# A change to a kernel

A Trainium2 kernel in Tile. Each change is traced through the code before it is run; then its result is given, and at the end why.

## The inputs

From the reference program:

~~~python
kernel_name = 'mk_adj_ffn_d1_adj_512_3b07e3'
def setup_inputs(seed: int = 0):
    np.random.seed(seed)
    _w = jnp.asarray
    def _rec_inputs():
        import jax
        import jax.numpy as jnp
        _gk = jax.random.key(seed)
        x = -0.0005207 + 1.001 * jax.random.normal(jax.random.fold_in(_gk, 1), (4096, 512), jnp.float32)
        _w = (1.0 + jnp.arange(4096, dtype=jnp.float32)) ** -0.5
        _w = _w / _w.mean()
        _pij = jnp.clip(0.00390625 * _w[:, None] * _w[None, :], 0.0, 1.0)
        _a = jax.random.uniform(jax.random.fold_in(_gk, 2), (4096, 4096)) < _pij
        _af = _a.astype(jnp.float32)
        adj = _af
        return x, adj
    x, adj = _rec_inputs()
    def _L0_gnn_setup():
        import jax, jax.numpy as jnp
        import numpy as np
        N = 4096
        INPUT_DIM = 512
        KEY_DIM = 64
        OUT_DIM = 512
        N_HEADS = 8
        IDENTITY_BIAS = 0.01
        MASK_VAL = 1e+16
        def _xavier(key, shape, gain=np.sqrt(2.0)):
            std = gain * np.sqrt(2.0 / (shape[-2] + shape[-1]))
            return jax.random.normal(key, shape, dtype=jnp.float32) * np.float32(std)
        key = jax.random.key(seed)
        kx, ka, kk, kq, kv, ko = jax.random.split(key, 6)
        node_matrix = jax.random.normal(kx, (N, INPUT_DIM), dtype=jnp.float32)
        adjacency_matrix = jax.random.bernoulli(ka, 0.01, (N, N)).astype(jnp.float32)
        Wks = _xavier(kk, (N_HEADS, INPUT_DIM, KEY_DIM))
        Wqs = _xavier(kq, (N_HEADS, INPUT_DIM, KEY_DIM))
        Wvs = _xavier(kv, (N_HEADS, INPUT_DIM, KEY_DIM))
        Wo = _xavier(ko, (N_HEADS, KEY_DIM, OUT_DIM))
        return {'node_matrix': node_matrix, 'adjacency_matrix': adjacency_matrix, 'Wks': Wks, 'Wqs': Wqs, 'Wvs': Wvs, 'Wo': Wo}
    _L0_gnn_all = _L0_gnn_setup()
    _L0_gnn_in = {k: v for k, v in _L0_gnn_all.items() if k in ('Wks', 'Wqs', 'Wvs', 'Wo', )}
    del _L0_gnn_all
    def _L0_ffn_setup():
        import jax, jax.numpy as jnp
        import numpy as np
        B, T, D = (4, 2048, 512)
        E, H, K = (8, 512, 2)
        key = jax.random.key(seed)
        ks = jax.random.split(key, 8)
        s_in = 1.0 / np.sqrt(D)
        s_h = 1.0 / np.sqrt(H)
        return {'x': jax.random.normal(ks[0], (B, T, D), dtype=jnp.float32), 'Wg': jax.random.uniform(ks[1], (D, E), jnp.float32, -s_in, s_in), 'bg': jax.random.uniform(ks[2], (E,), jnp.float32, -s_in, s_in), 'W1': jax.random.uniform(ks[3], (E, D, H), jnp.float32, -s_in, s_in), 'b1': jax.random.uniform(ks[4], (E, H), jnp.float32, -s_in, s_in), 'W2': jax.random.uniform(ks[5], (E, H, H), jnp.float32, -s_h, s_h), 'b2': jax.random.uniform(ks[6], (E, H), jnp.float32, -s_h, s_h)}
    _L0_ffn_all = _L0_ffn_setup()
    _L0_ffn_in = {k: v for k, v in _L0_ffn_all.items() if k in ('Wg', 'bg', 'W1', 'b1', 'W2', 'b2', )}
    del _L0_ffn_all
    return {
        "x": x,
        "adj": adj,
        "L0_gnn_Wks": _L0_gnn_in["Wks"],
        "L0_gnn_Wqs": _L0_gnn_in["Wqs"],
        "L0_gnn_Wvs": _L0_gnn_in["Wvs"],
        "L0_gnn_Wo": _L0_gnn_in["Wo"],
        "L0_ffn_Wg": _L0_ffn_in["Wg"],
        "L0_ffn_bg": _L0_ffn_in["bg"],
        "L0_ffn_W1": _L0_ffn_in["W1"],
        "L0_ffn_b1": _L0_ffn_in["b1"],
        "L0_ffn_W2": _L0_ffn_in["W2"],
        "L0_ffn_b2": _L0_ffn_in["b2"],
    }
~~~

## The kernel

This version passes the check below. Parts that the changes do not touch are left out, as marked.

~~~python
from contextlib import ExitStack
import concourse.bass as bass
import concourse.tile as tile
from concourse import mybir
from concourse.bass import ts
from concourse.masks import make_identity
from concourse._compat import with_exitstack
F32 = mybir.dt.float32
BF16 = mybir.dt.bfloat16
I32 = mybir.dt.int32
U16 = mybir.dt.uint16
F16 = mybir.dt.float16
AF = mybir.ActivationFunctionType
ALU = mybir.AluOpType
AX = mybir.AxisListType
PSUM = bass.MemoryType.PSUM
DRAM = bass.MemoryType.DRAM
P = 128
EPS = 1e-5
IDENTITY_BIAS = 0.01
# ... lines 21 to 29 stand in the diff
@with_exitstack
def kernel_body(
    ctx: ExitStack,
# ... lines 33 to 46 left out
):
    nc = tc.nc
    dram = ctx.enter_context(tc.tile_pool(name="dram", bufs=1, space=DRAM))
    flag_d = dram.tile([1, 1], I32, name="flag_d")
    fast(tc, dram, flag_d, x, adj, Wks, Wqs, Wvs, Wo, Wg, bg, W1, b1, W2, b2, out)
    with tc.tile_pool(name="flag", bufs=1) as fp:
        flag = fp.tile([1, 1], I32, name="flag")
        nc.sync.dma_start(out=flag, in_=flag_d)
        bad = nc.values_load(
            flag[:, 0:1], min_val=0, max_val=1,
            skip_runtime_bounds_check_because="a sum of comparisons, at most 1",
# ... lines 58 to 63 left out
def _fast(ctx, tc, dram, flag_d, x, adj, Wks, Wqs, Wvs, Wo, Wg, bg, W1, b1, W2, b2, out):
    nc = tc.nc
    N, D = x.shape
    H, _, KD = Wks.shape
    E, _, HID = W1.shape
    DC = D // P
    HC = HID // P
    NT = N // P
    TB = 512
    TPB = TB // P
    NP = H * KD // P
    HD = H * KD
# ... lines 76 to 82 stand in the diff
    NB = (2 * N + E * (P - 1)) // P
    W = D + 4
    ctx.enter_context(tc.manual_schedule())
    kv_d = dram.tile([N + 1, KVW], I32, name="kv_d")
    q_d = dram.tile([P, NP, N], F32, name="q_d")
    xs_d = dram.tile([E * R + P, W], F32, name="xs_d")
    const = ctx.enter_context(tc.tile_pool(name="const", bufs=1))
    ident = const.tile([P, P], F32, name="ident")
    make_identity(nc, ident)
    eye = const.tile([P, P], F32, name="eye")
    nc.vector.tensor_scalar_mul(eye, ident, float(EYE_GAIN))
    eps = const.tile([P, 1], F32, name="eps")
    nc.vector.memset(eps, EPS)
    bits = const.tile([P, NW, 16], U16, name="bits")
    for k in range(16):
        nc.vector.memset(bits[:, :, k], 1 << k)
    below = const.tile([P, P], BF16, name="below")
# ... lines 100 to 104 left out
    ones = const.tile([P, P], BF16, name="ones")
    nc.vector.memset(ones, 1.0)
    own_words = const.tile([P, NT, NW], U16, name="own_words")
    idx = []
    for g in range(NT // GL):
# ... lines 110 to 118 stand in the diff
    nc.vector.memset(count, 0.0)
    start_e = const.tile([P, E], F32, name="start_e")
    nc.gpsimd.iota(start_e, pattern=[[R, E]], base=0, channel_multiplier=0,
                   allow_small_or_imprecise_dtypes=True)
    before = const.tile([P, E, E], F32, name="before")
# ... lines 124 to 126 left out
    blank = const.tile([P, W], F32, name="blank")
    nc.vector.memset(blank, 0.0)
    nc.gpsimd.iota(blank[:, D : D + 1].bitcast(I32), pattern=[[0, 1]], base=N,
                   channel_multiplier=1)
    def places(g, ind, lp, psp, ptag):
        t0 = g * GL
        F = [P, GL, NT]
# ... lines 134 to 136 left out
        hold = {}
        def wide(a):
            return a.unsqueeze(2).to_broadcast(F)
# ... lines 140 to 181 left out
        def outer():
            rank, shift, base = hold["rank"], hold["shift"], hold["base"]
            place = lp.tile([P, GL, NT], F32, tag="place", name=f"place_{g}")
            part = lp.tile([P, GL, NT], F32, tag="part", name=f"part_{g}")
# ... lines 186 to 216 left out
    def group_lists(g, rp, ohp, psp, ptag):
        T = max(sum(ROOM[g * GL + t]) for t in range(GL))
        B2 = NT // 2
        hold = {"oh": {}}
# ... lines 221 to 242 left out
        def quads(b2):
            if b2 == 0:
                hold["ps"] = psp.tile([P, P], F32, tag=ptag, name=f"list_{g}")
            oh = hold["oh"].pop(b2)
            for k in range(2):
                for t in range(GL):
                    nc.tensor.matmul(
# ... lines 250 to 252 left out
                        skip_group_check=True,
                    )
        def copy():
            l = rp.tile([P, P], F32, tag="l", name=f"l_{g}")
            nc.scalar.copy(l, hold["ps"])
            hold["l"] = l
# ... lines 259 to 273 left out
    with ExitStack() as s1:
        adjp = s1.enter_context(tc.tile_pool(name="adj", bufs=7))
        wp = s1.enter_context(tc.tile_pool(name="wqkv", bufs=1))
        work = s1.enter_context(tc.tile_pool(name="p1", bufs=2))
        lp = s1.enter_context(tc.tile_pool(name="places", bufs=1))
        ohp = s1.enter_context(tc.tile_pool(name="oh", bufs=5))
        rp = s1.enter_context(tc.tile_pool(name="rr", bufs=1))
        ps_t = s1.enter_context(tc.tile_pool(name="ps1t", bufs=1, space=PSUM))
        ps_m = s1.enter_context(tc.tile_pool(name="ps1m", bufs=2, space=PSUM))
        ps_w = s1.enter_context(tc.tile_pool(name="ps1w", bufs=1, space=PSUM))
# ... lines 284 to 309 left out
        def stats(i):
            st = work.tile([P, nc.vector.BN_STATS_DIM], F32, tag="stats", name=f"st_{i}")
# ... lines 312 to 317 left out
        def norm(i):
            mv, rstd = mvs.pop(i)
            nc.vector.reciprocal(rstd, rstd)
            xns[i] = work.tile([P, D], F32, tag="xn", name=f"xn_{i}")
            nc.vector.tensor_scalar(
                xns[i], xts.pop(i), mv[:, 0:1], rstd, op0=ALU.subtract, op1=ALU.mult
            )
        turning = {}
        def turn_x(i, part):
            b, t = divmod(i, TPB)
            if part == 0:
                turning[i] = ps_t.tile([P, DC, P], F32, tag="pt", name=f"pt_{i}")
            pt = turning[i]
# ... lines 331 to 367 left out
        words = wp.tile([P, NT, NT, NW], U16, name="words")
        count2 = wp.tile([P, P, 2], F16, name="count2")
        nc.gpsimd.iota(count2, pattern=[[1, P], [0, 2]], base=0, channel_multiplier=0,
                       allow_small_or_imprecise_dtypes=True)
        val_f = wp.tile([P, GL, 2, NT // 2], F32, name="val_f")
        nc.gpsimd.iota(val_f, pattern=[[0, GL], [0, 2], [P, NT // 2]], base=1,
                       channel_multiplier=1, allow_small_or_imprecise_dtypes=True)
        val = wp.tile([P, GL * NT], F16, name="val")
# ... lines 376 to 384 left out
        for g in range(NT // GL):
            rm = lp.tile([P, GL, 3], F32, name=f"room{g}")
            for t in range(GL):
# ... lines 388 to 393 stand in the diff
        inds, wst = {}, {}
        def masks(h):
            a = ats.pop(h).bitcast(BF16)
# ... lines 397 to 402 left out
            wst[h] = work.tile([P, 512], F32, tag="ws", name=f"ws_{h}")
            nc.scalar.copy(wst[h], pwd)
        def turn_masks(h):
# ... lines 406 to 408 left out
            ws = wst.pop(h)
            pt = ps_w.tile([P, 4, GL, 32], F32, tag="wT", name=f"pwt_{h}")
            for m in range(4):
                nc.tensor.transpose(
                    pt[:, m].rearrange("p t w -> p (t w)"), ws[:, ts(m, P)], ident
                )
            b0 = 4 * c
            nc.scalar.copy(words[:, b0 : b0 + 4, g * GL : (g + 1) * GL, :], pt[:, :, :, :NW])
            nc.vector.tensor_single_scalar(
                inds[g][:, :, :, b0 : b0 + 4].rearrange("p t h b -> p b t h"),
                pt[:, :, :, NW : NW + 2], 0.0, op=ALU.is_gt,
            )
            if c == g:
# ... lines 422 to 425 left out
                nc.scalar.copy(
                    own_words[:, g * GL : (g + 1) * GL, :],
                    words.rearrange("p b i w -> p (b i) w")[
                        :, o0 : o0 + (GL - 1) * (NT + 1) + 1 : NT + 1, :
                    ],
                )
# ... lines 432 to 438 stand in the diff
                    ].bitcast(I32),
                )
        jobs = {}
        def job(n, f, *args):
            jobs.setdefault(n, []).append(lambda: f(*args))
        begins = [0]
        for i in range(NT):
            begins.append(begins[-1] + (2 * DC if i < TPB else 3 * DC))
            s = begins[i]
            if i + 1 < NT:
                job(s + 5, turn_x, i + 1, 0)
                job(s + 6, turn_x, i + 1, 1)
            if i + 2 < NT:
                job(s, stats, i + 2)
                job(s + 3, norm, i + 2)
                job(s + 4, load_x, i + 3)
        for h in range(NHC):
            s = 5 + 5 * h
            job(s, masks, h)
            job(s + 1, load_a, h + 7)
# ... lines 459 to 483 left out
        job(40, extras)
        slot = 0
        def step():
            nonlocal slot
            for f in jobs.pop(slot, []):
                f()
            slot += 1
        def project_q(b, p):
            pq = ps_m.tile([P, TB], F32, tag="mm", name=f"pq_{b}_{p}")
            for c in range(DC):
                step()
                nc.tensor.matmul(
                    pq, w["q"][:, c, ts(p, P)], xTs[b][:, c, :],
                    start=(c == 0), stop=(c == DC - 1),
                )
            qT = work.tile([P, TB], F32, tag="qT", bufs=3, name=f"qT_{b}_{p}")
            nc.scalar.mul(qT, pq, KD ** -0.5)
# ... lines 501 to 507 stand in the diff
                    step()
                    nc.tensor.matmul(
# ... lines 510 to 518 stand in the diff
        for p in range(NP):
            project_q(NT // TPB - 1, p)
        while jobs:
            step()
    tail = ctx.enter_context(tc.tile_pool(name="tail", bufs=1, side="right"))
    wff = ctx.enter_context(tc.tile_pool(name="wff", bufs=1, side="right"))
    w1 = wff.tile([P, E, DC, HID], F32, name="w1")
# ... lines 526 to 580 stand in the diff
            nc.sync.dma_start(out=qs[i], in_=q_d[:, :, ts(i, P)])
        def load_xi(i):
            xs_[i] = mid.tile([P, W], F32, tag="x", bufs=8, name=f"x_{i}")
# ... lines 584 to 730 stand in the diff
                g = group_of[i]
                m = groups[g]
                xi = xs_[i][:, :D]
                nc.vector.tensor_add(xi, xi, hold["py"])
                nc.sync.dma_start(out=out[ts(i, P), :], in_=xi)
                if g not in gst:
                    gst[g] = small.tile([P, 2, 4], F32, tag="mvg", name=f"mvg_{g}")
                k = m.index(i)
# ... lines 739 to 754 stand in the diff
            hold = {}
            def root():
                mv = gst[g]
                var = small.tile([P, 4], F32, tag="var", name=f"var_{g}")
                nc.vector.tensor_scalar_add(var[:, :G], mv[:, 1, :G], EPS)
                half = small.tile([P, 4], I32, tag="half", name=f"half_{g}")
                nc.vector.tensor_single_scalar(
                    half[:, :G], var[:, :G].bitcast(I32), 1, op=ALU.logical_shift_right
                )
                y = small.tile([P, 4], F32, tag="root", name=f"root_{g}")
                nc.vector.tensor_scalar(
                    y[:, :G].bitcast(I32), half[:, :G], -1.0, float(RSQRT_MAGIC),
                    op0=ALU.mult, op1=ALU.add,
                )
                nc.vector.tensor_scalar_mul(var[:, :G], var[:, :G], -0.5)
                for k in range(3):
                    t = small.tile([P, 4], F32, tag="rt", name=f"rt_{g}_{k}")
# ... lines 772 to 782 left out
            def norm(k):
                xi = xs_[m[k]]
                nc.scalar.activation(
                    xi[:, :D], xi[:, :D], AF.Identity, bias=hold["shift"][:, k : k + 1],
                    scale=hold["y"][:, k : k + 1],
                )
                nc.gpsimd.iota(xi[:, D : D + 1].bitcast(I32), pattern=[[0, 1]],
                               base=m[k] * P, channel_multiplier=1)
            def flip(k):
                i = m[k]
                pt = ps_m.tile([P, DC, P], F32, tag="m", name=f"px_{i}")
# ... lines 794 to 809 left out
            def rank():
                l = hold["l"][:, :G]
                F = [P, G, E, E]
                own = l.unsqueeze(3).to_broadcast(F)
# ... lines 814 to 816 left out
                same = small.tile([P, 4, E, E], F32, tag="same", bufs=1, name=f"same_{g}")[:, :G]
# ... lines 818 to 822 left out
            def place():
# ... lines 824 to 826 left out
                upto = small_tile("upto", [5, E], BF16)
# ... lines 828 to 832 left out
            def number_places():
                chosen, upto = hold["chosen"], hold["upto"]
# ... lines 835 to 849 left out
                    hold["slot"] = small.tile(
                        [P, 2, 4], I32, tag="slot_i", bufs=3, name=f"slot_i_{g}"
                    )
# ... lines 853 to 860 left out
                nc.vector.tensor_copy(hold["slot"][:, j, :G], slot[:, j, :G])
# ... lines 862 to 867 left out
            def finish():
# ... lines 869 to 872 left out
                nc.vector.reciprocal(w2_[:, 0, :G], more[:, :G])
# ... lines 874 to 879 left out
            def scatter(k, j):
                nc.gpsimd.memset(tick, 0.0)
                s = nc.gpsimd.indirect_dma_start(
                    out=xs_d,
                    out_offset=bass.IndirectOffsetOnAxis(
                        ap=hold["slot"][:, j, k : k + 1], axis=0
                    ),
                    in_=xs_[m[k]], in_offset=None,
                )
                for t in scatters:
                    tc.declare_no_dep(s.ins, t.ins, reason="other rows")
# ... lines 891 to 904 stand in the diff
            n = reserve(n + 2, 2)
            at(n, number_places)
            at(n + 1, keep_places)
            at(n + 2, lambda: pick(0))
            at(n + 3, lambda: pick(1))
            at(n + 4, weigh)
            at(n + 5, finish)
# ... lines 912 to 920 stand in the diff
            out=wo, in_=Wo.rearrange("h k o -> (h k) o").rearrange("(c p) o -> p c o", p=P)
        )
        S = len(steps)
        issued = 0
        def issue(upto):
            nonlocal issued
# ... lines 927 to 937 stand in the diff
            nonlocal turned
            while turned < min(S, n + 1):
# ... lines 940 to 952 stand in the diff
                    i = steps[n]["i"]
                    load_xi(i)
                    if 2 <= i < 2 + E:
                        nc.sync.dma_start(
                            out=w1[:, i - 2], in_=W1[i - 2].rearrange("(c p) f -> p c f", p=P)
# ... lines 958 to 968 stand in the diff
                w2 = w2p.tile([P, E, HC, D], F32, name="w2")
                for e in range(E):
                    nc.scalar.dma_start(
                        out=w2[:, e], in_=W2[e].rearrange("(c p) f -> p c f", p=P)
                    )
            n += 1
        pn = ps_m.tile([P, E], F32, tag="m", name="pn")
# ... lines 976 to 989 stand in the diff
        nc.vector.tensor_max(badb, fine[:, 1:2], fine[:, 0:1])
        pb = ps_m.tile([P, 1], F32, tag="m", name="pb")
        nc.tensor.matmul(pb, ones, badb, start=True, stop=True)
        bad_i = tail.tile([1, 1], I32, name="bad_i")
        nc.vector.tensor_single_scalar(bad_i, pb[:1], 0.5, op=ALU.is_gt)
        nc.sync.dma_start(out=flag_d, in_=bad_i)
        full = tail.tile([P, NT], F32, name="full")
        nc.gpsimd.iota(full, pattern=[[P, NT]], base=0, channel_multiplier=0,
                       allow_small_or_imprecise_dtypes=True)
        more = tail.tile([P, E, NT], F32, name="more")
        nc.vector.tensor_tensor(
            more, number.unsqueeze(2).to_broadcast([P, E, NT]),
            full.unsqueeze(1).to_broadcast([P, E, NT]), op=ALU.is_gt,
        )
        tiles_e = tail.tile([P, E], F32, name="tiles_e")
        nc.vector.tensor_reduce(tiles_e, more, axis=AX.X, op=ALU.add)
        none = tail.tile([P, E], F32, name="none")
        nc.vector.memset(none, 0.0)
        upto = tail.tile([P, E], F32, name="upto_e")
        nc.vector.tensor_tensor_scan(
            upto, tiles_e, none, initial=0.0, op0=ALU.add, op1=ALU.add
# ... lines 1011 to 1020 left out
        nc.vector.tensor_reduce(expert, past, axis=AX.X, op=ALU.add)
        nc.vector.tensor_mul(past, past, tiles_e.unsqueeze(1).to_broadcast([P, NB, E]))
        first = tail.tile([P, NB], F32, name="first")
        nc.vector.tensor_reduce(first, past, axis=AX.X, op=ALU.add)
# ... lines 1025 to 1042 left out
    for e in range(E):
        last = nc.values_load(
# ... lines 1045 to 1051 left out
    with ExitStack() as s4:
        work = s4.enter_context(tc.tile_pool(name="p4", bufs=2))
        bbp = s4.enter_context(tc.tile_pool(name="bb", bufs=1, side="right"))
        ps_x = s4.enter_context(tc.tile_pool(name="ps_x", bufs=2, space=PSUM))
        ps_h = s4.enter_context(tc.tile_pool(name="ps_h", bufs=2, space=PSUM))
        ps_t = s4.enter_context(tc.tile_pool(name="ps_t", bufs=2, space=PSUM))
        ps_y = s4.enter_context(tc.tile_pool(name="ps_y", bufs=2, space=PSUM))
        bb = bbp.tile([P, 2, E, D], F32, name="bb")
        for k, b_ in enumerate((b1, b2)):
# ... lines 1061 to 1073 left out
        def turn(b):
            pt = ps_x.tile([P, DC, P], F32, tag="x", name=f"pt_e{b}")
# ... lines 1076 to 1095 left out
        def turn_hidden(b):
            pt = ps_t.tile([P, HC, P], F32, tag="t", name=f"pht_{b}")
# ... lines 1098 to 1102 left out
        def second(b):
            py = ps_y.tile([P, D], F32, tag="y", name=f"py_e{b}")
# ... lines 1105 to 1139 left out
def general(ctx, tc, x, adj, Wks, Wqs, Wvs, Wo, Wg, bg, W1, b1, W2, b2, out):
    nc = tc.nc
    N, D = x.shape
    H, _, KD = Wks.shape
    E, _, HID = W1.shape
    DC = D // P
    HC = HID // P
    NT = N // P
    TB = 512
    NTB = N // TB
    TPB = TB // P
    NP = H * KD // P
    QW = 1024
    NQ = N // QW
    GT = 4
    NG = NT // GT
    const = ctx.enter_context(tc.tile_pool(name="const", bufs=1))
    dram = ctx.enter_context(tc.tile_pool(name="dram", bufs=1, space=DRAM))
    ident = const.tile([P, P], F32, name="ident")
# ... lines 1159 to 1177 left out
    def transposed(psum, dst, src, name):
        pt = psum.tile([P, DC, P], F32, tag="pt", name=f"pt_{name}")
# ... lines 1180 to 1182 left out
    with tc.tile_pool(name="kv", bufs=1) as kv:
        kT = kv.tile([P, NP, N], F32, name="kT")
        v = kv.tile([P, NT, H * KD], F32, name="v")
        with tc.tile_pool(name="wqkv", bufs=1) as wp, tc.tile_pool(
            name="p1", bufs=3
        ) as work, tc.tile_pool(name="p1b", bufs=2) as block, tc.tile_pool(
            name="ps1t", bufs=2, space=PSUM
        ) as ps_t, tc.tile_pool(name="ps1", bufs=4, space=PSUM) as ps:
# ... lines 1191 to 1198 left out
            for b in range(NTB):
# ... lines 1200 to 1207 left out
                for p in range(NP):
                    pk = ps.tile([P, TB], F32, tag="mm", name=f"pk_{b}_{p}")
# ... lines 1210 to 1231 left out
        with tc.tile_pool(name="wo", bufs=1) as wop, tc.tile_pool(
            name="adj", bufs=NQ + 1
        ) as adjp, tc.tile_pool(name="sc", bufs=2 * NQ) as scp, tc.tile_pool(
            name="pT", bufs=3
        ) as pTp, tc.tile_pool(name="p2", bufs=2) as work, tc.tile_pool(
            name="p2o", bufs=1
        ) as single, tc.tile_pool(name="small", bufs=3) as small, tc.tile_pool(
            name="ps_s", bufs=2, space=PSUM
        ) as ps_s, tc.tile_pool(name="ps_t", bufs=2, space=PSUM) as ps_t, tc.tile_pool(
            name="ps_o", bufs=1, space=PSUM
        ) as ps_o, tc.tile_pool(name="ps_e", bufs=1, space=PSUM) as ps_e:
            wo = wop.tile([P, NP, D], F32, name="wo")
# ... lines 1244 to 1266 left out
            def scores(i, h):
                pr, r0 = divmod(h * KD, P)
                if h == 0:
                    rinv[i] = work.tile([P, H], F32, tag="rinv", name=f"rinv_{i}")
                s, top = [], None
                for j in range(NQ):
                    pss = ps_s.tile([P, QW], F32, tag="s", name=f"ps_{i}_{h}_{j}")
                    for m in range(QW // 512):
                        nc.tensor.matmul(
                            pss[:, ts(m, 512)],
                            q_in[i][r0 : r0 + KD, pr, :],
                            kT[r0 : r0 + KD, pr, j * QW + m * 512 : j * QW + (m + 1) * 512],
                            start=True, stop=True,
                        )
                    sj = scp.tile([P, QW], F32, tag="s", name=f"s_{i}_{h}_{j}")
                    new = small.tile([P, 1], F32, tag=f"top{j}", name=f"top_{i}_{h}_{j}")
                    nc.vector.tensor_tensor_reduce(
                        out=sj, in0=pss, in1=bias[i][j], scale=1.0,
                        scalar=-3.0e38 if top is None else top,
                        op0=ALU.add, op1=ALU.max, accum_out=new,
                    )
                    top = new
                    s.append(sj)
                neg = small.tile([P, 1], F32, tag="neg", name=f"neg_{i}_{h}")
                nc.vector.tensor_scalar_mul(neg, top, -1.0)
                sums = small.tile([P, NQ], F32, tag="sums", name=f"sums_{i}_{h}")
                for j in range(NQ):
                    nc.scalar.activation(
                        s[j], s[j], AF.Exp, bias=neg, accum_out=sums[:, j : j + 1]
                    )
                total = small.tile([P, 1], F32, tag="total", name=f"total_{i}_{h}")
                nc.vector.reduce_sum(total, sums, axis=AX.X)
                nc.vector.reciprocal(rinv[i][:, h : h + 1], total)
                return s
# ... lines 1301 to 1330 left out
            def project(i, o):
                xt = x_in.pop(i)
                pt = ps_e.tile([P, NP, P], F32, tag="e", name=f"poT_{i}")
                for c in range(NP):
                    nc.tensor.transpose(pt[:, c, :], o[:, ts(c, P)], ident)
                oT = single.tile([P, NP, P], F32, tag="oT", name=f"oT_{i}")
                nc.scalar.copy(oT, pt)
                py = ps_e.tile([P, D], F32, tag="e", name=f"py_{i}")
                for c in range(NP):
                    nc.tensor.matmul(
                        py, oT[:, c, :], wo[:, c, :], start=(c == 0), stop=(c == NP - 1)
                    )
                nc.vector.tensor_add(xt, xt, py)
                nc.gpsimd.dma_start(out=out[ts(i, P), :], in_=xt)
# ... lines 1345 to 1364 left out
    with tc.tile_pool(name="wffn", bufs=1) as wp, tc.tile_pool(name="route", bufs=1) as rp:
# ... lines 1366 to 1385 left out
        before = rp.tile([P, E, E], F32, name="before")
# ... lines 1387 to 1398 left out
        with tc.tile_pool(name="p3", bufs=3) as work, tc.tile_pool(
            name="p3s", bufs=3
        ) as small, tc.tile_pool(name="ps3t", bufs=2, space=PSUM) as ps_t, tc.tile_pool(
            name="ps3", bufs=2, space=PSUM
        ) as ps, tc.tile_pool(name="ps3p", bufs=2, space=PSUM) as ps_p:
# ... lines 1404 to 1425 left out
                same = small.tile([P, E, E], F32, tag="same", name=f"same_{i}")
# ... lines 1427 to 1440 left out
                slot = small.tile([P, 2], F32, tag="slot", name=f"slot_{i}")
# ... lines 1442 to 1475 left out
            full = rp.tile([P, NT], F32, name="full")
# ... lines 1477 to 1487 left out
            upto = rp.tile([P, E], F32, name="upto")
# ... lines 1489 to 1527 left out
        with tc.tile_pool(name="p4", bufs=2) as work, tc.tile_pool(
            name="ps_x", bufs=2, space=PSUM
        ) as ps_x, tc.tile_pool(name="ps_h", bufs=2, space=PSUM) as ps_h, tc.tile_pool(
            name="ps_t", bufs=2, space=PSUM
        ) as ps_t, tc.tile_pool(name="ps_y", bufs=2, space=PSUM) as ps_y:
# ... lines 1533 to 1624 left out
    for i, (shape, dtype) in enumerate(_OUTS):
# ... lines 1626 to 1631 left out
~~~

## The check

Each version is built for the chip and then run in the instruction-level simulator with its race detector on. The run must end, and the outputs must be finite and agree with the reference within bounds. A version can fail by a data race, a semaphore race, a deadlock, NaN or inf, wrong values, a read of memory that it has not written, or a refusal by the build. The simulator fills memory that was never written with NaN and refuses most reads of bytes that still belong to an earlier tile. Tile gives a tile its slot at its first write; tiles of one tag take their slots in the order in which the code first writes them, while other ready work may be reordered; a deadlock over slots is found when the kernel is built.

## Change 1, to the kernel above

~~~diff
--- before.py
+++ after.py
@@ -21,9 +21,9 @@
 MASK_VAL = 1e16
 RSQRT_MAGIC = 0x5F3759DF
 ROOM = [
-    (11, 14, 3), (7, 7, 6), (7, 5, 6), (6, 4, 6), (5, 4, 6), (6, 3, 5), (5, 3, 5), (5, 3, 5),
-    (4, 3, 5), (5, 2, 5), (4, 3, 4), (4, 3, 4), (4, 2, 5), (4, 2, 4), (4, 2, 4), (4, 2, 4),
-    (4, 2, 4), (3, 3, 3), (3, 3, 3), (4, 2, 3), (3, 2, 4), (3, 2, 4), (3, 2, 4), (3, 2, 4),
+    (3, 22, 3), (6, 8, 6), (6, 6, 6), (6, 4, 6), (5, 5, 5), (5, 4, 5), (5, 3, 5), (5, 3, 5),
+    (4, 4, 4), (5, 2, 5), (4, 3, 4), (4, 3, 4), (4, 3, 4), (4, 2, 4), (4, 2, 4), (4, 2, 4),
+    (4, 2, 4), (3, 3, 3), (3, 3, 3), (3, 3, 3), (3, 3, 3), (3, 3, 3), (3, 3, 3), (3, 3, 3),
 ] + [(3, 2, 3)] * 8
 SUM_MIN, SUM_MAX = 1e-20, 1e30
 EYE_GAIN = 1.010050167084168057
@@ -76,7 +76,9 @@
     NW = P // 16
     GL = 4
     CW = 32
-    KVW = 2 * HD + NT * NW // 2
+    VW = KD + 1
+    HV = HD + H * VW
+    KVW = HV + NT * NW // 2
     BIG = 4096.0
     HALF = P // 2
     R = N + P
@@ -110,9 +112,7 @@
         longest = max(sum(ROOM[g * GL + t]) for t in range(GL))
         idx.append(const.tile([P, GL, longest], I32, name=f"idx{g}"))
     over = const.tile([P, NT], F32, name="over")
-    ones_f = const.tile([P, HALF], F32, name="ones_f")
-    nc.vector.memset(ones_f, 1.0)
-    inverses = const.tile([2 * NT, NP * P], F32, name="inverses")
+    inverses = const.tile([P, NT, H], F32, name="inverses")
     wg = const.tile([P, DC, E], F32, name="wg")
     bg_sb = const.tile([P, E], F32, name="bg_sb")
     count = const.tile([P, E], BF16, name="count")
@@ -388,6 +388,9 @@
                 for c in range(3):
                     nc.gpsimd.memset(rm[:, t, c : c + 1], float(P * ROOM[g * GL + t][c]))
             rooms.append(rm)
+        kvrs = [wp.tile([P, HV], F32, name=f"kvr{k}") for k in range(2)]
+        for t in kvrs:
+            nc.gpsimd.memset(t[:, HD:].rearrange("p (h v) -> p h v", v=VW)[:, :, KD:], 1.0)
         zero = wp.tile([1, KVW], I32, name="zero")
         nc.gpsimd.memset(zero, 0)
         nc.gpsimd.dma_start(out=kv_d[0:1, :], in_=zero)
@@ -432,7 +435,7 @@
             if c == NH - 1 and g % 4 == 3:
                 h0 = g // 4 * (NT // 2)
                 nc.scalar.dma_start(
-                    out=kv_d[1:, 2 * HD + h0 * NW // 2 : 2 * HD + (h0 + NT // 2) * NW // 2]
+                    out=kv_d[1:, HV + h0 * NW // 2 : HV + (h0 + NT // 2) * NW // 2]
                     .rearrange("(b p) w -> p b w", p=P),
                     in_=words.rearrange("p b i w -> p b (i w)")[
                         :, :, h0 * NW : (h0 + NT // 2) * NW
@@ -501,7 +504,7 @@
             nc.scalar.dma_start(out=q_d[:, p, ts(b, TB)], in_=qT)
         for i in range(NT):
             b, t = divmod(i, TPB)
-            kvr = work.tile([P, 2 * HD], F32, tag="kvr", name=f"kvr_{i}")
+            kvr = kvrs[i % 2]
             for k, n in enumerate(("k", "v")):
                 pk = ps_m.tile([P, HD], F32, tag="mm", name=f"p{n}_{i}")
                 for c in range(DC):
@@ -510,9 +513,15 @@
                         pk, xTs[b][:, c, ts(t, P)], w[n][:, c, :],
                         start=(c == 0), stop=(c == DC - 1),
                     )
-                nc.scalar.copy(kvr[:, ts(k, HD)], pk)
+                if n == "k":
+                    nc.scalar.copy(kvr[:, :HD], pk)
+                else:
+                    nc.scalar.copy(
+                        kvr[:, HD:].rearrange("p (h v) -> p h v", v=VW)[:, :, :KD],
+                        pk.rearrange("p (h v) -> p h v", v=KD),
+                    )
             nc.scalar.dma_start(
-                out=kv_d[1 + i * P : 1 + (i + 1) * P, : 2 * HD], in_=kvr.bitcast(I32)
+                out=kv_d[1 + i * P : 1 + (i + 1) * P, :HV], in_=kvr.bitcast(I32)
             )
             if b > 0:
                 project_q(b - 1, t)
@@ -526,55 +535,49 @@
     xs_ = {}
     scatters = []
     with ExitStack() as s2:
-        ps_m = s2.enter_context(tc.tile_pool(name="ps_m", bufs=1, space=PSUM))
+        ps_m = s2.enter_context(tc.tile_pool(name="ps_m", bufs=2, space=PSUM))
         ps_o = s2.enter_context(tc.tile_pool(name="ps_o", bufs=1, space=PSUM))
         small = s2.enter_context(tc.tile_pool(name="small", bufs=3, side="right"))
         mid = s2.enter_context(tc.tile_pool(name="mid", bufs=1, side="right"))
         s3 = ExitStack()
-        ps_s = s3.enter_context(tc.tile_pool(name="ps_s", bufs=2, space=PSUM))
-        ps_k = s3.enter_context(tc.tile_pool(name="ps_k", bufs=2, space=PSUM))
-        kvp = s3.enter_context(tc.tile_pool(name="kvp", bufs=9))
+        ps_s = s3.enter_context(tc.tile_pool(name="ps_s", bufs=1, space=PSUM))
+        ps_k = s3.enter_context(tc.tile_pool(name="ps_k", bufs=1, space=PSUM))
+        kvp = s3.enter_context(tc.tile_pool(name="kvp", bufs=13))
         step = s3.enter_context(tc.tile_pool(name="step", bufs=4))
         qp = s3.enter_context(tc.tile_pool(name="qp", bufs=1))
         steps = []
         for i in range(NT):
             ta, tm, tb = ROOM[i]
-            halves = []
-            a_ = [("a", k) for k in range(ta)]
-            b_ = [("b", ta + tm + k) for k in range(tb)]
-            while a_ or b_:
-                if a_:
-                    halves.append(a_.pop(0))
-                if b_:
-                    halves.append(b_.pop(0))
-            order = [("own", None), ("mid", ta)]
-            for k in range(1, tm + 1):
-                upto = len(halves) * k // tm
-                order += halves[len(halves) * (k - 1) // tm : upto]
+            order = [("own", ())]
+            for k in range(max(tm, ta)):
                 if k < tm:
-                    order.append(("mid", ta + k))
+                    order.append(("both", (ta + k,)))
+                if k < ta:
+                    order.append(("split", (k, ta + tm + k)))
             for k, (kind, at) in enumerate(order):
-                steps.append(dict(i=i, kind=kind, at=at, k=k, last=k == len(order) - 1))
+                steps.append(dict(i=i, kind=kind, at=at, k=k, last=k == len(order) - 1,
+                                  kv=[], wv=[], kT=[]))
         later = {}
         def at(n, job):
             later.setdefault(n, []).append(job)
-        def gather(s):
+        def gather(s, x):
             st = steps[s]
-            g = kvp.tile([P, KVW], I32, tag="kv", name=f"kv_{s}")
+            g = kvp.tile([P, KVW], I32, tag="kv", name=f"kv_{s}_{x}")
             i = st["i"]
             if st["kind"] == "own":
                 nc.sync.dma_start(
-                    out=g[:, : 2 * HD], in_=kv_d[1 + i * P : 1 + (i + 1) * P, : 2 * HD]
+                    out=g[:, :HV], in_=kv_d[1 + i * P : 1 + (i + 1) * P, :HV]
                 )
             else:
+                a = st["at"][x]
                 nc.gpsimd.indirect_dma_start(
                     out=g, out_offset=None, in_=kv_d,
                     in_offset=bass.IndirectOffsetOnAxis(
-                        ap=idx[i // GL][:, i % GL, st["at"] : st["at"] + 1], axis=0
+                        ap=idx[i // GL][:, i % GL, a : a + 1], axis=0
                     ),
                 )
-            st["kv"] = g.bitcast(F32)
-            st["wv"] = g[:, 2 * HD :].bitcast(U16)
+            st["kv"].append(g.bitcast(F32))
+            st["wv"].append(g[:, HV:].bitcast(U16))
         qs = {}
         def load_q(i):
             qs[i] = qp.tile([P, NP, P], F32, tag="q", bufs=3, name=f"q_{i}")
@@ -584,147 +587,129 @@
             nc.sync.dma_start(out=xs_[i][:, :D], in_=x[ts(i, P), :])
         def turn(s):
             st = steps[s]
-            g, i = st["kv"], st["i"]
-            pk = ps_k.tile([P, NP, P], F32, tag="k", name=f"pkT_{s}")
-            for p in range(NP):
-                nc.tensor.transpose(pk[:, p, :], g[:, ts(p, P)], ident)
-            kT = step.tile([P, NP, P], F32, tag="kT", name=f"kT_{s}")
-            nc.scalar.copy(kT, pk)
-            st["kT"] = kT
+            i = st["i"]
+            nk = len(st["kv"])
+            pk = ps_k.tile([P, 2, 2, NP, HALF], F32, tag="k", name=f"pkT_{s}")
+            for x, g in enumerate(st["kv"]):
+                for p in range(NP):
+                    for c in range(2):
+                        for r in range(2):
+                            nc.tensor.matmul(
+                                pk[r * KD : (r + 1) * KD, c, x, p, :],
+                                g[c * HALF : (c + 1) * HALF, p * P + r * KD : p * P + (r + 1) * KD],
+                                ident[c * HALF : (c + 1) * HALF, c * HALF : (c + 1) * HALF],
+                                start=True, stop=True,
+                            )
+            kT = step.tile([P, 2, 2, NP, HALF], F32, tag="kT", bufs=3, name=f"kT_{s}")
+            nc.scalar.copy(
+                kT[:, :, :nk].rearrange("p c x j k -> p c (x j k)"),
+                pk[:, :, :nk].rearrange("p c x j k -> p c (x j k)"),
+            )
+            st["kT"] = [kT[:, :, x] for x in range(nk)]
+            t = step.tile([P, NW, 16], U16, tag="t", bufs=6, name=f"t_{s}")
             if st["kind"] == "own":
-                wv, bv = own_words[:, i, :], bits
+                words = [own_words[:, i, :]]
             else:
-                wv = st["wv"][:, i * NW : (i + 1) * NW]
-                bv = bits
-                if st["kind"] == "a":
-                    wv, bv = wv[:, : NW // 2], bits[:, : NW // 2]
-                elif st["kind"] == "b":
-                    wv, bv = wv[:, NW // 2 :], bits[:, NW // 2 :]
-            nw = bv.shape[1]
-            t = step.tile([P, NW, 16], U16, tag="t", bufs=6, name=f"t_{s}")
-            nc.vector.tensor_tensor(
-                t[:, :nw], wv.unsqueeze(2).to_broadcast([P, nw, 16]), bv, op=ALU.bitwise_and
-            )
-            st["t"] = t[:, :nw].rearrange("p w k -> p (w k)")
+                words = [wv[:, i * NW : (i + 1) * NW] for wv in st["wv"]]
+            nw = NW // len(words)
+            for x, wv in enumerate(words):
+                w = slice(x * nw, (x + 1) * nw)
+                nc.vector.tensor_tensor(
+                    t[:, w], wv[:, w].unsqueeze(2).to_broadcast([P, nw, 16]), bits[:, w],
+                    op=ALU.bitwise_and,
+                )
+            st["t"] = t.rearrange("p w k -> p (w k)")
             if st["kind"] == "own":
                 m = step.tile([P, P], F32, tag="m", bufs=2, name=f"m_{s}")
                 nc.vector.scalar_tensor_tensor(
                     m, st["t"], 0.0, eye, op0=ALU.is_gt, op1=ALU.max
                 )
                 st["m"] = m
-        accs, os_ = {}, {}
+        os_ = {}
         def scores(s):
             st = steps[s]
-            i, kind = st["i"], st["kind"]
-            q, kT = qs[i], st["kT"]
-            full = kind in ("own", "mid")
-            nq = P if full else HALF
-            h0 = HALF if kind == "b" else 0
+            q, parts = qs[st["i"]], st["kT"]
+            nq = P // len(parts)
             ps = ps_s.tile([P, 2, HD], F32, tag="s", name=f"ps_{s}")
-            for p in range(NP):
-                for r in range(2):
-                    for c in range(2):
-                        nc.tensor.matmul(
-                            ps[c * HALF : (c + 1) * HALF, r, p * nq : (p + 1) * nq],
-                            kT[r * KD : (r + 1) * KD, p, c * HALF : (c + 1) * HALF],
-                            q[r * KD : (r + 1) * KD, p, h0 : h0 + nq],
-                            start=True, stop=True,
-                        )
-            pr = step.tile([P, H, P], F32, tag="pr", bufs=6, name=f"pr_{s}")
-            shape = [P, H, nq]
-            if full:
-                p3 = pr
-                nc.scalar.activation(
-                    pr.rearrange("p h q -> p (h q)"), ps.rearrange("p r f -> p (r f)"), AF.Exp
-                )
-            else:
-                p3 = pr.rearrange("p h q -> p (h q)")[:, :HD].rearrange("p (h q) -> p h q", q=nq)
-                nc.scalar.activation(
-                    p3.rearrange("p (r a) q -> p r (a q)", r=2), ps[:, :, : HD // 2], AF.Exp
-                )
-            if kind == "own":
-                nc.vector.tensor_mul(p3, p3, st["m"].unsqueeze(1).to_broadcast(shape))
+            for x, kT in enumerate(parts):
+                for p in range(NP):
+                    for r in range(2):
+                        for c in range(2):
+                            nc.tensor.matmul(
+                                ps[c * HALF : (c + 1) * HALF, r,
+                                   p * P + x * nq : p * P + (x + 1) * nq],
+                                kT[r * KD : (r + 1) * KD, c, p, :],
+                                q[r * KD : (r + 1) * KD, p, x * nq : (x + 1) * nq],
+                                start=True, stop=True,
+                            )
+            pr = step.tile([P, H, P], F32, tag="pr", bufs=3, name=f"pr_{s}")
+            nc.scalar.activation(
+                pr.rearrange("p h q -> p (h q)"), ps.rearrange("p r f -> p (r f)"), AF.Exp
+            )
+            if st["kind"] == "own":
+                nc.vector.tensor_mul(pr, pr, st["m"].unsqueeze(1).to_broadcast([P, H, P]))
             else:
                 nc.vector.scalar_tensor_tensor(
-                    p3, st["t"].unsqueeze(1).to_broadcast(shape), 0.0, p3,
+                    pr, st["t"].unsqueeze(1).to_broadcast([P, H, P]), 0.0, pr,
                     op0=ALU.is_gt, op1=ALU.mult,
                 )
-            st["pr"] = p3
-            if kind == "own":
-                accs[i] = mid.tile([P, H, P], F32, tag="acc", bufs=2, name=f"acc_{i}")
-                return
-            acc = accs[i]
-            if st["k"] == 1:
-                nc.vector.tensor_add(acc, p3, steps[s - 1]["pr"])
-            else:
-                part = acc[:, :, h0 : h0 + nq]
-                nc.vector.tensor_add(part, part, p3)
+            st["pr"] = pr
         def values(s):
             st = steps[s]
-            i, kind = st["i"], st["kind"]
-            full = kind in ("own", "mid")
-            if kind == "own":
-                os_[i] = ps_o.tile([P, NP, P], F32, tag="o", name=f"o_{i}")
-            o, g, p3 = os_[i], st["kv"], st["pr"]
-            nq = P if full else HALF
-            h0 = HALF if kind == "b" else 0
+            i = st["i"]
+            if st["k"] == 0:
+                os_[i] = ps_o.tile([P, 2, 512], F32, tag="o", name=f"o_{i}")
+            o, kv, pr = os_[i], st["kv"], st["pr"]
             for h in range(H):
                 p, hd = divmod(h, 2)
-                nc.tensor.matmul(
-                    o[hd * KD : (hd + 1) * KD, p, h0 : h0 + nq],
-                    g[:, HD + h * KD : HD + (h + 1) * KD], p3[:, hd * NP + p, :],
-                    start=(kind == "own" and p == 0), stop=st["last"],
-                    skip_group_check=True,
-                )
+                for c in range(2):
+                    nc.tensor.matmul(
+                        o[c * HALF : (c + 1) * HALF, h // NP, (h % NP) * VW : (h % NP + 1) * VW],
+                        pr[:, hd * NP + p, c * HALF : (c + 1) * HALF],
+                        kv[c % len(kv)][:, HD + h * VW : HD + (h + 1) * VW],
+                        start=(st["k"] == 0 and h % NP == 0), stop=st["last"],
+                        skip_group_check=True,
+                    )
         groups = [list(range(g, g + 4)) for g in range(0, NT - 4, 4)] + [
             [NT - 4, NT - 3], [NT - 2], [NT - 1]
         ]
         group_of = {i: g for g, m in enumerate(groups) for i in m}
         gst = {}
         ends = [n for n, st in enumerate(steps) if st["last"]]
-        taken = set()
+        taken = {}
         for n in ends:
-            taken.update((n, n + 1, n + 3, n + 4, n + 5))
+            for k in (1, 2, 3):
+                taken[n + k] = taken.get(n + k, 0) + 1
         def reserve(n, length):
-            while any(n + k in taken for k in range(length)):
+            while any(taken.get(n + k, 0) >= 2 for k in range(length)):
                 n += 1
-            taken.update(n + k for k in range(length))
+            for k in range(length):
+                taken[n + k] = taken.get(n + k, 0) + 1
             return n
         def end_of(i, n):
             hold = {}
-            def copy_o():
-                o = mid.tile([P, NP, P], F32, tag="osb", name=f"osb_{i}")
-                nc.scalar.copy(o, os_[i])
-                hold["o"] = o
-            def add_up():
-                ps = ps_m.tile([P, NP * P], F32, tag="m", name=f"sums_{i}")
-                for r in range(2):
-                    nc.tensor.matmul(
-                        ps[r * KD : (r + 1) * KD, :], ones_f,
-                        accs[i][:, r * NP : (r + 1) * NP, :].rearrange("p h q -> p (h q)"),
-                        start=True, stop=True,
-                    )
-                hold["sums"] = ps
-            def invert():
-                r = mid.tile([P, NP * P], F32, tag="rb", bufs=1, name=f"rb_{i}")
-                nc.vector.reciprocal(r, hold["sums"])
-                hold["r"] = r
             def scale():
-                on, r = hold["o"], hold["r"]
+                o = os_[i][:, :, : NP * VW].rearrange("p b (h v) -> p b h v", v=VW)
+                r = inverses[:, i].rearrange("p (b h) -> p b h", b=2)
+                nc.vector.reciprocal(r, o[:, :, :, KD])
+                on = mid.tile([P, 2, NP, KD], F32, tag="on", name=f"on_{i}")
                 nc.vector.tensor_mul(
-                    on.rearrange("p c q -> p (c q)"), on.rearrange("p c q -> p (c q)"), r
-                )
-                hold["on"] = on
-                for k in range(2):
-                    nc.sync.dma_start(
-                        out=inverses[2 * i + k : 2 * i + k + 1, :], in_=r[k * KD : k * KD + 1, :]
-                    )
+                    on, o[:, :, :, :KD], r.unsqueeze(3).to_broadcast([P, 2, NP, KD])
+                )
+                hold["on"] = on.rearrange("p b h v -> p (b h v)")
+            def flip_o():
+                pt = ps_m.tile([P, NP, P], F32, tag="m", name=f"po_{i}")
+                for c in range(NP):
+                    nc.tensor.transpose(pt[:, c, :], hold["on"][:, ts(c, P)], ident)
+                oT = mid.tile([P, NP, P], F32, tag="oT", name=f"oT_{i}")
+                nc.scalar.copy(oT, pt)
+                hold["oT"] = oT
             def project(c0):
                 if c0 == 0:
                     hold["py"] = ps_m.tile([P, D], F32, tag="m", name=f"py_{i}")
                 for c in range(c0, c0 + 2):
                     nc.tensor.matmul(
-                        hold["py"], hold["on"][:, c, :], wo[:, c, :],
+                        hold["py"], hold["oT"][:, c, :], wo[:, c, :],
                         start=(c == 0), stop=(c == NP - 1),
                     )
             def residual():
@@ -739,16 +724,14 @@
                 stats = small.tile([P, nc.vector.BN_STATS_DIM], F32, tag="stats", name=f"sb_{i}")
                 nc.vector.bn_stats(stats, xi)
                 nc.vector.bn_aggr(gst[g][:, :, k], stats)
-            copy_o()
-            add_up()
-            at(n + 1, invert)
-            at(n + 2, scale)
-            at(n + 3, lambda: project(0))
-            at(n + 4, lambda: project(2))
-            at(n + 5, residual)
+            scale()
+            at(n + 1, flip_o)
+            at(n + 2, lambda: project(0))
+            at(n + 3, lambda: project(2))
+            at(n + 4, residual)
             g = group_of[i]
             if i == groups[g][-1]:
-                route(g, n + 6)
+                route(g, n + 5)
         def route(g, n):
             m = groups[g]
             G = len(m)
@@ -891,14 +874,13 @@
                 scatters.append(s)
             at(n, root)
             n += 1
-            last = n
+            f = last = n
             for k in range(G):
-                at(n, lambda k=k: norm(k))
-                f = reserve(n + 1, 1)
+                at(n + k, lambda k=k: norm(k))
+                f = reserve(max(n + k, f) + 1, 1)
                 at(f, lambda k=k: flip(k))
-                last = reserve(f + 2, 1)
+                last = reserve(max(f + 1, last + 1), 1)
                 at(last, lambda k=k: gate(k))
-                n = last
             n = last + 1
             at(n, rank)
             at(n + 1, place)
@@ -912,9 +894,8 @@
             n += 6
             for k in range(G):
                 for j in range(2):
-                    at(n, lambda k=k, j=j: scatter(k, j))
-                    n += 1
-        AHEAD = 8
+                    at(n + k, lambda k=k, j=j: scatter(k, j))
+        AHEAD = 7
         tick = small.tile([1, 1], F32, bufs=1, name="tick")
         wo = mid.tile([P, NP, D], F32, name="wo")
         nc.scalar.dma_start(
@@ -927,11 +908,9 @@
             while issued < min(upto, S):
                 st = steps[issued]
                 if st["k"] == 0:
-                    if st["i"] == 0:
-                        load_q(0)
-                    if st["i"] + 1 < NT:
-                        load_q(st["i"] + 1)
-                gather(issued)
+                    load_q(st["i"])
+                for x in range(max(1, len(st["at"]))):
+                    gather(issued, x)
                 issued += 1
         turned = 0
         def turn_upto(n):
@@ -940,13 +919,16 @@
                 turn(turned)
                 turned += 1
         issue(AHEAD)
-        turn_upto(4)
-        for n in range(3):
+        turn_upto(3)
+        for n in range(2):
             scores(n)
         n = 0
         while n < S or any(k >= n for k in later):
-            if n + 3 < S:
-                scores(n + 3)
+            if n + 2 < S:
+                scores(n + 2)
+            turn_upto(n + 4)
+            for job in later.pop(n, []):
+                job()
             if n < S:
                 values(n)
                 if n + 3 < S and steps[n + 3]["last"]:
@@ -958,11 +940,7 @@
                         )
                 if steps[n]["last"]:
                     end_of(steps[n]["i"], n)
-            for job in later.pop(n, []):
-                job()
-            if n < S:
                 issue(n + 1 + AHEAD)
-                turn_upto(n + 5)
             if n == S:
                 s3.close()
                 w2p = ctx.enter_context(tc.tile_pool(name="w2p", bufs=1))
@@ -976,14 +954,14 @@
         nc.tensor.matmul(pn, ones, count, start=True, stop=True)
         number = tail.tile([P, E], F32, name="number")
         nc.vector.tensor_copy(number, pn)
-        fl = tail.tile([2 * NT, NP * P], F32, name="fl")
-        nc.vector.tensor_single_scalar(fl, inverses, 1.0 / SUM_MAX, op=ALU.is_ge)
+        inv = inverses.rearrange("p i h -> p (i h)")
+        fl = tail.tile([P, NT * H], F32, name="fl")
+        nc.vector.tensor_single_scalar(fl, inv, 1.0 / SUM_MAX, op=ALU.is_ge)
         nc.vector.scalar_tensor_tensor(
-            fl, inverses, 1.0 / SUM_MIN, fl, op0=ALU.is_le, op1=ALU.mult
+            fl, inv, 1.0 / SUM_MIN, fl, op0=ALU.is_le, op1=ALU.mult
         )
         fine = tail.tile([P, 2], F32, name="fine")
-        nc.vector.memset(fine, 1.0)
-        nc.vector.tensor_reduce(fine[: 2 * NT, 0:1], fl, axis=AX.X, op=ALU.min)
+        nc.vector.tensor_reduce(fine[:, 0:1], fl, axis=AX.X, op=ALU.min)
         nc.vector.tensor_reduce(fine[:, 1:2], over, axis=AX.X, op=ALU.max)
         badb = tail.tile([P, 1], BF16, name="badb")
         nc.vector.tensor_single_scalar(fine[:, 0:1], fine[:, 0:1], 0.5, op=ALU.is_lt)
~~~

### Trace

1. The diff, in order.
   - `ROOM`: new triples.
   - `KVW = HV + 128`, with `VW = 65`, `HV = 1032`.
   - `inverses` becomes [P, 32, 8]; `ones_f` goes.
   - `kvrs`: two fixed tiles in `wp`, with ones columns.
   - The word region of `kv_d` starts at `HV`.
   - The v copy is strided by 65.
   - PSUM: `ps_m` 2, `ps_s` 1, `ps_k` 1; `kvp` 13.
   - Steps become own, both and split; split gathers two tiles.
   - `turn`: 64x64 matmuls by `ident`; `kT` bufs 3.
   - `scores`, `pr` bufs 3; `values` puts queries on partitions, two banks.
   - End of tile: `scale`, `flip_o`, `project`; `reserve` counts to two.
   - Route timing, scatters, `AHEAD` 7, loop order, `fl` and `fine`.

2. `ROOM` and steps. A split pairs `(k, ta + tm + k)`, which needs ta equal to tb. The triples (3,22,3), (6,8,6), (6,6,6), (6,4,6), (5,5,5), (5,4,5), (5,3,5), (4,4,4), (5,2,5), (4,3,4), (4,2,4), (3,3,3), (3,2,3) all satisfy it. Tile 0 gives 1 + 22 + 3 = 26 steps; a (3,2,3) tile gives own, both, split, both, split, split: 6. The widest list is still 28. Could room 3 for one-sided keys of tile 0 be too small? The placement lines are left out; overflow has the `over` array, which feeds `fine`, `badb` and the flag read for the fallback. Nothing printed shows wrong data from it.

3. `kv_d` coverage. Rows 1 and up: columns 0..1031 come from `kvr`, 1032..1159 from the two word DMAs (h0 = 0 and 16, 64 columns each). Row 0 comes from `zero`, full `KVW`. Are the ones columns written? The GpSimd memset covers `[:, :, KD:]` of both `kvrs`, and the Scalar copy touches only `:KD`, so they persist over all 16 uses of each tile. Reuse at i and i+2 is a write after the DMA's read on a tracked tile, which gets a semaphore. Names `kvr0` and `kvr1` give separate tiles, as `idx{g}` does.

4. `gather`. The own step loads `g[:, :HV]` only; does anything read its word part? `turn` takes `own_words` for own, so no. For the others the whole 1160 columns land.

5. `kvp` with 13 slots. After `values(n)`, steps up to n+7 are issued, so steps n+1..n+7 are live. The densest run is in (5,2,5): own, b, s, b, s, s, s, s. A window b s b s s s s holds 2 + 10 = 12 tiles; s b s s s s own also holds 12. The start issues own b s b s b s = 10. Thirteen is never exceeded.

6. `turn` banks. `pk` [P,2,2,4,64] has c stride 2048 B, one bank. Row tile is c, since operands start at partition c * 64. Different row tiles into one PSUM bank at once would collide, says the Trainium skill's PSUM page; here row tile 0 writes bank 0 and row tile 1 bank 1. Output is [64 dims, 64 keys] at partitions r * 64. For nk = 1 the copy reads only x = 0, all written.

7. `scores`. Row tile is r and bank is r. For split, x = 0 writes query columns 0..63 and x = 1 writes 64..127 of each p, so `Exp` reads only written columns. Mask: `wv[:, w]` takes words 0..3 from the first list and 4..7 from the second, matching the queries.

8. `values`. Head h goes to bank h//4, columns (h%4) * 65, at most 260. `start` is true at k == 0 for h = 0 and h = 4, for each c. `first_mm` clears a bank by the quadrants written (same page): c = 0 clears quadrants 0 and 1, c = 1 quadrants 2 and 3. Heads 1..3 then find clear bits on their columns and overwrite; later steps add. No second start hits an open group. `kv[c % len(kv)]` picks the second list for c = 1 in a split.

9. PSUM total: `ps_m` 2 x 1, `ps_o` 2, `ps_s` 2, `ps_k` 2 = 8 banks. The earlier 1 + 1 + 4 + 2 = 8 shows that no hidden tag adds one.

10. Slot order. The prologue turns 0..3 (`turned < min(S, n + 1)`) with three `kT` slots. Does `kT_3` deadlock? Its Scalar copy waits for the matmuls of `scores(0)`. Those follow `pk_3` on TensorE, and `pk_3` waits only for copy 2. `exp(0)` follows copy 3 on Scalar, but `scores(0)` does not need it. There is no cycle. The old prologue turned 0..4 with four slots, the same excess of one. In steady state n+3 and n+4 are turned and unscored: two. `pr`: steps n, n+1, n+2 are live before `values(n)`: three. `t` needs at most four and has six. `q` spans at most steps n+3..n+7, two tiles.

11. `scale`. Column 64 of each head is the sum of masked exponentials, since the ones column multiplies them. The reciprocal goes PSUM to SBUF; the multiply has one PSUM input. `on` is head-major, so its transposed chunk c meets `wo[:, c, :]` with features c * 128 + p. `o_{i+1}` waits for `scale`, traced before `values(n+1)`.

12. `ps_m` slots. `py` lives n+2 to the residual at n+4, but only n+1..n+3 are marked. Could a job at n+4, traced before the residual, want a third slot? That needs a spanning `number_places` tile and another job together. Within one route they are sequential. In the tail, with e the end of tile 29: `gate` of tile 29 lands on e+10 beside tile 30's residual, one other tile; number places of that group are at e+12 and e+13; tile 30's flip is pushed to e+14. Two slots suffice.

13. Route order. Does `flip(k+1)` run before `gate(k)` and overwrite a shared `hold` entry? The gate takes the first free slot from f+1, and the next flip starts there too, with the gate appended first. The order stays flip, gate, flip.

14. `x` with eight slots: in the tightest stretch scatters end about e+24; the load of tile i+8 comes no earlier than about e+27. Traced order holds.

15. SBUF change, per partition: kvp +18848, kT +4096, pr -12288, mid -8192, const -1280, fl -1024: +160 B. The full total cannot be formed from the printed lines.

16. Flag: `inverses` is fully written, 32 tiles x 8; `fine[:, 0:1]` now covers 128 partitions, so the dropped memset is covered.

17. Forecast: no step leads to a failure. The riskiest new access is the two-bank accumulation in `values`, closed by `start=(st["k"] == 0 and h % NP == 0)`. The rest of the doubt is space and the hidden placement lines. A pass is expected.

Verdict before the run: it passes the check (chance of passing: 83 in 100).

### Result

The version passed the check.

## Why change 1 passed

A near version deadlocked:

~~~text
DeadlockException: Deadlock detected!
Tile x_16_18706 (needed by I-18707, InstDMACopy from kernel.py::587) is waiting for a slot of tag 'x' of pool 'mid' (bufs=8); all of that tag's slots are held by x_10_14804, x_11_15499, x_12_16231, x_13_16861, x_14_17476, x_15_18091, x_8_13397, x_9_14119.
If the tiles on a line above must be live at the same time, raise bufs= for their tag or give some of them another tag.
  line 1606, in kernel: with _tile.TileContext(nc) as tc:
~~~

From that version to this one:

~~~diff
--- before.py
+++ after.py
@@ -677,11 +677,13 @@
         gst = {}
         ends = [n for n, st in enumerate(steps) if st["last"]]
-        taken = set()
+        taken = {}
         for n in ends:
-            taken.update((n + 1, n + 2, n + 3, n + 4))
+            for k in (1, 2, 3):
+                taken[n + k] = taken.get(n + k, 0) + 1
         def reserve(n, length):
-            while any(n + k in taken for k in range(length)):
+            while any(taken.get(n + k, 0) >= 2 for k in range(length)):
                 n += 1
-            taken.update(n + k for k in range(length))
+            for k in range(length):
+                taken[n + k] = taken.get(n + k, 0) + 1
             return n
         def end_of(i, n):
@@ -873,12 +875,11 @@
             at(n, root)
             n += 1
-            last = n
+            f = last = n
             for k in range(G):
-                at(n, lambda k=k: norm(k))
-                f = reserve(n + 1, 1)
+                at(n + k, lambda k=k: norm(k))
+                f = reserve(max(n + k, f) + 1, 1)
                 at(f, lambda k=k: flip(k))
-                last = reserve(f + 2, 1)
+                last = reserve(max(f + 1, last + 1), 1)
                 at(last, lambda k=k: gate(k))
-                n = last
             n = last + 1
             at(n, rank)
@@ -894,6 +895,5 @@
             for k in range(G):
                 for j in range(2):
-                    at(n, lambda k=k, j=j: scatter(k, j))
-                    n += 1
+                    at(n + k, lambda k=k, j=j: scatter(k, j))
         AHEAD = 7
         tick = small.tile([1, 1], F32, bufs=1, name="tick")
~~~

The place most easily broken is tag `x` (`bufs=8`). `load_xi(i)` runs three steps before tile i ends, and x_16 needs x_8's slot, which is free only after x_8's scatters.

Let e be the end of tile 11. Tiles 12 to 16 take 8 + 7 + 7 + 7 + 7 = 36 steps, so x_16 loads at e+33. In the near version each gate waited for `reserve(f + 2, 1)`, four steps after every end were barred, and `n = last` chained the tiles. That gives gates at e+13, e+20, e+27 and e+34, and the first scatter at e+47. The load is issued before the scatters that would free its slot, so the build reports x_16 waiting while x_8 to x_15 hold all eight.

Here `taken.get(n + k, 0) >= 2` and `last = reserve(max(f + 1, last + 1), 1)` give gates at e+8, e+9, e+11 and e+13, and x_8's scatters at e+22, before e+33.

With six-step tiles the scatters run e+21 to e+24 and the load comes at e+27.

That x_16 waits while x_8 to x_15 hold all eight slots comes from the message; that x_8's scatters are its last accessors, and the counts, come from the code. Two jobs per step rely on `ps_m` having `bufs=2`. The near version gives no program, so nothing reaches a chip; this pass settles nothing there either.

The trace in hindsight. Step 14 decided it: scatters ending at "about e+24" against a load at "about e+27" recount exactly, though step 17 named `values` as the riskiest access.

Step 12 is false twice. "number places of that group are at e+12 and e+13": gate at e+10, rank e+11, place e+12, and `reserve(n + 2, 2)` gives e+13 and e+14. "tile 30's flip is pushed to e+14": e+13 and e+14 then count two, so it lands at e+15.

Step 2 left placement to unprinted lines, and the space total of step 15 could not be formed. The pass settles, for the simulator and build, slots, space and values on these inputs.

To carry over. When a kernel with a hand-made schedule delays the last reader of a rotating tile, count in steps from the same tile end both that reader and the load that reuses its slot, at the tiles with the fewest steps as well as where reservations collide.
